# Decoder layer with self-attention, cross-attention and a ternary-weight feed-forward block

A Trainium2 kernel in raw Bass, and a series of changes to it. Each change is traced through the code, then its result is given.

The kernel runs three programs in turn: `setup` prepares the weights, `attention` computes self-attention and cross-attention, and `ffn` computes the feed-forward part from a DRAM scratch tensor. `attention` walks 32 groups of four batches as a software pipeline: each step runs a self slot (`x` is `slf`, `y` is `crs`) and a cross slot (`x` is `crs`, `y` is `slf`). In a slot, chain `y` computes scores, exponentials and values for group `att`, while chain `x` finishes the output projection of group `tail` and projects group `proj`. PE writes the PSUM banks `slf.bk` and `crs.bk`, ACT and DVE empty them, Pool computes low halves of float16 splits, and SP moves the data. Each engine runs its own instruction stream, and counted semaphores order the engines.

## The inputs

The reference program's inputs, by name, type and shape:

~~~text
x: float32 [128, 128, 256]
ctx_1024: float32 [128, 128, 256]
mask_1x1xSxS2_ik1: int32 [1, 1, 128, 128]
L0_attn_Wq: float32 [256, 256]
L0_attn_bq: float32 [256]
L0_attn_Wk: float32 [256, 256]
L0_attn_bk: float32 [256]
L0_attn_Wv: float32 [256, 256]
L0_attn_bv: float32 [256]
L0_attn_Wo: float32 [256, 256]
L0_attn_bo: float32 [256]
L0_xattn_wq_w: float32 [256, 256]
L0_xattn_wq_b: float32 [256]
L0_xattn_wk_w: float32 [256, 256]
L0_xattn_wk_b: float32 [256]
L0_xattn_wv_w: float32 [256, 256]
L0_xattn_wv_b: float32 [256]
L0_xattn_wo_w: float32 [256, 256]
L0_xattn_wo_b: float32 [256]
L0_ffn_W_fc: float32 [1024, 256]
L0_ffn_ln_w: float32 [1024]
L0_ffn_ln_b: float32 [1024]
L0_ffn_W_proj: float32 [256, 1024]
~~~

## The kernel

This version passes the check below. Parts that the changes do not touch are left out, as marked.

~~~python
from contextlib import ExitStack
import concourse.bass as bass
from concourse import mybir
F32, F16, BF16, I32 = mybir.dt.float32, mybir.dt.float16, mybir.dt.bfloat16, mybir.dt.int32
ALU = mybir.AluOpType
ACT = mybir.ActivationFunctionType
AX = mybir.AxisListType
P = 128
B, S, D = 128, 128, 256
H = 16
HD = D // H
F = 1024
G = 4
NG = B // G
T = G * S
KT = D // P
FT = F // P
PAIRS = H // 2
HALF = 64
STACK = 3 * HD
QUADS = H // 4
VW = 32
WS = 8.0
SHIFT = WS * WS
EXP_SCALE = 1.0 / (HD ** 0.5 * SHIFT)
LN_EPS = 1e-5
GAMMA_EPS = 1e-6
MASKED = 1e-9
NEG = -1e30
HI, LO = 0, 1
SPLITS = ((HI, HI), (LO, HI), (HI, LO))
SQ, SK, SV, SO, XQ, XK, XV, XO = range(8)
STACK_DMAS = 3 * FT
class Inputs:
    def __init__(self, x, ctx, mask, sWq, sbq, sWk, sbk, sWv, sbv, sWo, sbo,
                 xWq, xbq, xWk, xbk, xWv, xbv, xWo, xbo, Wfc, lnw, lnb, Wp):
        self.x, self.ctx, self.mask = x, ctx, mask
        self.weights = [sWq, sWk, sWv, sWo, xWq, xWk, xWv, xWo]
        self.qk_biases = [sbq, sbk, xbq, xbk]
        self.v_biases, self.o_biases = [sbv, xbv], [sbo, xbo]
        self.Wfc, self.lnw, self.lnb, self.Wp = Wfc, lnw, lnb, Wp
# ... lines 42 to 60 left out
def allocators(nc, stack, program):
    sb = lambda name, shape, dt=F32: stack.enter_context(nc.sbuf_tensor(name, shape, dt))
    ps = lambda name, shape, dt=F32: stack.enter_context(nc.psum_tensor(name, shape, dt))
    sem = lambda name: program.enter_context(nc.semaphore(name))
    return sb, ps, sem
def wait(engine, sem, count):
    if not isinstance(count, int) or count > 0:
        engine.wait_ge(sem, count)
def decoder_layer_kernel(nc, ins, out):
    x2_dram = nc.dram_tensor("x2_scratch", (B, S, D), F32, kind="Internal").ap()
    with ExitStack() as stack:
        sb, _, _ = allocators(nc, stack, stack)
        sh = Shared(sb)
        setup(nc, stack, ins, sh)
        attention(nc, stack, ins, sh, x2_dram)
        ffn(nc, stack, sh, x2_dram, out)
def setup(nc, program, ins, sh):
# ... lines 78 to 80 left out
    with ExitStack() as stack:
# ... lines 82 to 107 left out
        NSMALL = 4 + 2 + 2 + 1 + 1
        with nc.Block() as block:
            @block.sync
            def _(sp):
                for n, w in enumerate(ins.weights):
                    sp.dma_start(wnat[:, n], w.rearrange("(m p) i -> p m i", p=P)).then_inc(w_in, 16)
                for n, b in enumerate(ins.qk_biases):
                    sp.dma_start(bcol[:, n], b.rearrange("(m p) -> p m", p=P), allow_slow_non_contiguous=True).then_inc(small_in, 16)
                for n, b in enumerate(ins.v_biases):
                    sp.dma_start(bv_col[:, n * KT:(n + 1) * KT], b.rearrange("(m p) -> p m", p=P), allow_slow_non_contiguous=True).then_inc(small_in, 16)
                sp.dma_start(lnb_col[:, :], ins.lnb.rearrange("(t p) -> p t", p=P), allow_slow_non_contiguous=True).then_inc(small_in, 16)
# ... lines 119 to 136 left out
            def _(pool):
                for t in (ident, ident16, identb):
                    nc.gpsimd.memset(t[:, :], 0.0).then_inc(zeroed, 1)
                nc.gpsimd.memset(ones[:, :], 1.0).then_inc(zeroed, 1)
                nc.gpsimd.memset(mhalf[:, :], -0.5).then_inc(zeroed, 1)
                nc.gpsimd.memset(sh.eps[:, :], LN_EPS).then_inc(zeroed, 1)
                pool.wait_ge(zeroed, 6)
                for t in (ident, ident16, identb):
                    nc.gpsimd.affine_select(out=t[:, :], in_=t[:, :], compare_op=ALU.not_equal, fill=1.0,
                                            base=0, pattern=[[-1, P]], channel_multiplier=1).then_inc(consts, 1)
            @block.vector
            def _(dve):
                dve.wait_ge(total_done, 1)
                nc.vector.tensor_scalar(thr[:, :], bank[:, 7, 0:2], 1.0 / (F * D), GAMMA_EPS, ALU.mult, ALU.add).then_inc(gamma_done, 1)
                dve.wait_ge(gamma_done, 1)
                nc.vector.tensor_scalar(nthr[:, :], thr[:, :], -0.5, None, ALU.mult).then_inc(thr_done, 1)
# ... lines 153 to 157 left out
                for n in range(2):
                    dve.wait_ge(neg_done, n + 1)
                    nc.vector.scalar_tensor_tensor(fnat[:, n], fnat[:, n], thr[:, n:n + 1], neg[:, n],
                                                   ALU.is_gt, ALU.subtract).then_inc(tern_done, 1)
                for n in range(8):
                    dve.wait_ge(w_hi, n + 1)
                    nc.vector.scalar_tensor_tensor(WT[:, n, LO].rearrange("p k o -> p (k o)"), bank[:, n, :], WS,
                                                   WT[:, n, HI].rearrange("p k o -> p (k o)"),
                                                   ALU.mult, ALU.subtract).then_inc(w_lo, 1)
                dve.wait_ge(small_in, 16 * NSMALL)
                nc.vector.tensor_scalar(bcol[:, :, :], bcol[:, :, :], WS, None, ALU.mult).then_inc(scaled, 1)
# ... lines 169 to 178 left out
                for kt in range(KT):
                    dve.wait_ge(f_T, kt + 1)
                    nc.vector.tensor_copy(wfcT[:, kt].rearrange("p (a h) -> p a h", a=2), bank[:, 2 * kt:2 * kt + 2, :]).then_inc(f_out, 1)
                dve.wait_ge(f_T, KT + 1)
                nc.vector.tensor_copy(wpT[:, :, :].rearrange("p (a t) d -> p a (t d)", a=4), bank[:, 4:8, :]).then_inc(f_out, 1)
                nc.vector.tensor_copy(wpT32[:, :, :].rearrange("p (a t) d -> p a (t d)", a=4), bank[:, 4:8, :]).then_inc(f_out, 1)
                dve.wait_ge(c2_mm, 1)
                nc.vector.tensor_copy(c2B[:, :], bank[:, 0, 0:D]).then_inc(c2_done, 1)
                dve.wait_ge(bo_mm, 1)
                nc.vector.scalar_tensor_tensor(boB[:, :, :].rearrange("p n d -> p (n d)"), bank[:, 2, :], 1.0 / WS,
# ... lines 189 to 202 left out
                dve.wait_ge(m_T, 1)
                nc.vector.tensor_copy(maskcT[:, :], bank[:, 1, 0:S]).then_inc(m_out, 1)
                for n in range(G):
                    nc.vector.tensor_scalar(maskBT4[:, n], bank[:, 1, 0:S], NEG, None, ALU.mult).then_inc(m_out, 1)
            @block.tensor
            def _(pe):
                pe.wait_ge(consts, 3)
                pe.wait_ge(abs_done, 2)
                nc.tensor.matmul(bank[:, 7, 0:2], ones[:, :], asum[:, :], start=True, stop=True).then_inc(total_done, 1)
                pe.wait_ge(gamma_done, 1)
                pe.wait_ge(w_in, 16 * 8)
# ... lines 214 to 245 left out
                pe.wait_ge(mc_done, 1)
                nc.tensor.transpose(bank[:, 1, 0:S], maskc[:, :], ident[:, :]).then_inc(m_T, 1)
class Chain:
    def __init__(self, name, sb, ps, sem, first_weight, prob):
# ... lines 250 to 317 left out
def attention(nc, program, ins, sh, x2_dram):
# ... lines 319 to 321 left out
    with ExitStack() as stack:
        sb, ps, sem = allocators(nc, stack, program)
        prob = sb("prob", [P, 2, 4, T])
        slf = Chain("self", sb, ps, sem, 0, prob)
        crs = Chain("cross", sb, ps, sem, 4, prob)
        cin = sb("ctx_in", [P, G, D])
        cs = sb("ctx_s", [P, 2, G, D], F16)
# ... lines 329 to 339 left out
        def present(g):
            return g if not isinstance(g, int) or 0 <= g < NG else None
        def step(slot, i):
            slot(crs, slf, present(i - 1), present(i), present(i + 1), present(i))
            slot(slf, crs, present(i + 1), present(i - 1), present(i), present(i + 2))
        def steps(engine, slot):
            for i in range(-2, 2):
                step(slot, i)
            with engine.Fori(2, NG - 2) as i:
                step(slot, i)
            for i in range(NG - 2, NG + 1):
                step(slot, i)
        def out_bank(ch, qd):
            return ch.bk[:, 2, :] if qd == QUADS - 1 else (slf if ch.cross else crs).bk[:, 2 + qd % 2, :]
        def turned_bank(ch, qd):
            return ch.bk[:, 1, :] if qd == QUADS - 1 else (slf if ch.cross else crs).bk[:, (0, 1, 3)[qd], :]
        def stack_rows(sp, ch, g, block, heads):
            parts, done, count = ((slice(1, 3), ch.qk_hi, 4), (slice(0, 3, 2), ch.qk_lo, 2), (slice(1, 4, 2), ch.qk_lo, 4))[block]
            if not heads:
                return
            sp.wait_ge(done, 4 * g + count)
            for j in heads:
                rows, to = slice(HD * j, HD * j + HD), HALF * (j % 2) + HD * block
                sp.dma_start(ch.stk[to:to + HD, :, j // 2], ch.qk[rows, parts]).then_inc(ch.stacked, 16)
        EARLY = {slf: 3, crs: 4}
        def sp_slot(sp, y, x, att, tail, proj, norm):
            if x.cross and proj is not None and present(proj + 1) is not None:
                ctx_group = ctx_groups[proj + 1]
                sp.wait_ge(cs_lo, proj + 1)
                sp.dma_start(cin[:, :, :], ctx_group).then_inc(c_loaded, 16)
            early = EARLY[x]
            if proj is not None:
                stack_rows(sp, x, proj, 0, range(early))
            if att is not None:
                sp.wait_ge(y.mT_out, att + 1)
                for r in range(2):
                    sp.dma_start(y.stk[HALF * r + STACK:HALF * (r + 1), 0].rearrange("p a k t -> p (a k) t"),
                                 y.negmT[:, :].unsqueeze(1).broadcast_to([H, PAIRS, T])).then_inc(y.m_in, 16)
            if proj is not None:
                stack_rows(sp, x, proj, 0, range(early, FT))
                stack_rows(sp, x, proj, 1, range(FT))
                stack_rows(sp, x, proj, 2, range(FT))
                if not x.cross and present(proj + 1) is not None:
                    x_group = x_groups[proj + 1]
                    sp.wait_ge(slf.xb_ready, proj + 1)
                    sp.dma_start(slf.src[:, :, :], x_group).then_inc(slf.loaded, 16)
            if x.cross and tail is not None:
                x2_group = x2_groups[tail]
                sp.wait_ge(crs.y_ready, tail + 1)
                sp.dma_start(x2_group, crs.att[:, :, :]).then_inc(stored, 16)
        FIRST, LAST = slice(0, D - 4 * HD), slice(D - 4 * HD, D)
        def pool_slot(pool, y, x, att, tail, proj, norm):
            def deviations():
                if norm is not None:
                    pool.wait_ge(y.var_ready, norm + 1)
                    wait(pool, y.xn_ready, norm)
                    nc.gpsimd.tensor_tensor(y.rstd[:, :], y.ve[:, :], sh.mhalf[:, :], ALU.pow).then_inc(y.rstd_ready, 1)
            def lo(src, split, hi_ready, lo_ready, count, cols=slice(0, D)):
                pool.wait_ge(hi_ready, count)
                nc.gpsimd.tensor_tensor(split[:, LO, :, cols], src[:, :, cols], split[:, HI, :, cols],
                                        ALU.subtract).then_inc(lo_ready, 1)
            if tail is not None:
                lo(x.att, x.asp, x.as_hi, x.as_lo, 2 * tail + 2, LAST)
            if x.cross:
                deviations()
                if norm is not None:
                    lo(y.xn, y.xs, y.xs_hi, y.xs_lo, norm + 1)
            if tail is not None:
                pool.wait_ge(x.xb_ready, tail + 1)
                if not x.cross:
                    wait(pool, crs.xb_ready, tail)
                pool.wait_ge(x.op_out, tail + 1)
                y_out = crs.att if x.cross else crs.src
                nc.gpsimd.tensor_tensor(y_out[:, :, :], x.att[:, :, :], x.xb[:, :, :], ALU.add).then_inc(x.y_ready, 1)
# ... lines 414 to 425 left out
        def qk_bank(ch, n):
            return ch.bk[:, ch.pb + n % 2, :]
        def act_qk(act, ch, g, n):
            act.wait_ge(ch.qk_mm, 4 * g + n + 1)
            if n == 0:
                wait(act, ch.stacked, 16 * STACK_DMAS * g)
            act.activation(ch.qk[:, 1 + n // 2, n % 2], qk_bank(ch, n), ACT.Identity,
                           bias=sh.bcol[:, 2 * ch.which + n // 2, n % 2:n % 2 + 1]).then_inc(ch.qk_hi, 1)
        def act_slot(y, x, att, tail, proj, norm):
            act = nc.scalar
            def both(turned, hl, bank, ready, g):
                if g is not None:
                    act.wait_ge(turned, g + 1)
                    act.activation(hl[:, :].rearrange("p a k t -> p a (k t)"), x.bk[:, bank:bank + 2, :].bitcast(F16),
                                   ACT.Copy).then_inc(ready, 1)
            def split_context():
                if norm is not None:
                    act.wait_ge(c_loaded, 16 * norm + 16)
                    act.activation(cs[:, HI], cin[:, :, :], ACT.Copy).then_inc(cs_hi, 1)
            def split_norm():
                if norm is not None:
                    act.wait_ge(y.xn_ready, norm + 1)
                    act.activation(y.xs[:, HI], y.xn[:, :, :], ACT.Copy).then_inc(y.xs_hi, 1)
            def split_outputs(ch, g, quads, cols):
                if g is not None:
                    act.wait_ge(ch.ao_ready, 4 * g + quads)
                    act.activation(ch.asp[:, HI, :, cols], ch.att[:, :, cols], ACT.Copy).then_inc(ch.as_hi, 1)
            def tiles(*some):
                if proj is not None:
                    for n in some:
                        act_qk(act, x, proj, n)
            def values_out():
                if proj is not None:
                    for n in range(2):
                        act.wait_ge(x.v_mm, 2 * proj + n + 1)
                        act.activation(x.vals[:, 2 * n:2 * n + 2, :, 0:HD].rearrange("p b h d -> p (b h) d"),
                                       x.bk[:, x.pb + n, :].rearrange("p (a d) -> p a d", d=HD), ACT.Copy).then_inc(x.v_ready, 1)
            def products_out():
                if tail is not None:
                    act.wait_ge(x.op_mm, tail + 1)
                    act.activation(x.att[:, :, :].rearrange("p b d -> p (b d)"), x.bk[:, x.tb:x.tb + 2, :].rearrange("p a d -> p (a d)"),
                                   ACT.Copy, scale=1.0 / WS).then_inc(x.op_out, 1)
            if x.cross:
                both(x.xT_ready, x.xhl, x.pb, x.xhl_ready, proj)
                split_outputs(x, tail, 4, LAST)
                both(cT_ready, chl, x.tb, chl_ready, proj)
                tiles(0, 1)
                both(x.aT_ready, x.ahl, x.tb, x.ahl_ready, tail)
                tiles(2, 3)
            else:
                split_outputs(x, tail, 4, LAST)
                both(x.xT_ready, x.xhl, x.pb, x.xhl_ready, proj)
                both(x.aT_ready, x.ahl, x.tb, x.ahl_ready, tail)
                tiles(0, 1, 2, 3)
            if att is not None:
                if y.cross:
                    act.wait_ge(earg_ready, att + 1)
                    act.activation(ew[:, :, :].rearrange("p b h -> p (b h)"), earg[:, :], ACT.Exp, scale=HD ** -0.5).then_inc(ew_ready, 1)
                act.wait_ge(y.mT_ready, att + 1)
                wait(act, y.m_in, 32 * att)
                act.activation(y.negmT[:, :], y.bk[0:H, 0, 0:T // 2].bitcast(F16), ACT.Copy).then_inc(y.mT_out, 1)
            if x.cross:
                values_out()
                if att is None:
                    products_out()
            else:
                products_out()
                values_out()
            if att is not None:
                for n in range(H):
                    qd = n // 4
                    if n == 4 and x.cross:
                        products_out()
                    if n == 8 and y.cross:
                        split_context()
                    if n == (12 if y.cross else 8):
                        split_norm()
                    if n % 4 == 0 and qd > 1:
                        act.wait_ge(y.pv_done, 4 * att + qd - 1)
                    act.wait_ge(y.st_mm, 16 * att + n + 1)
                    act.activation(y.prob[:, qd % 2, n % 4], y.bk[:, n % 4, :], ACT.Exp, scale=EXP_SCALE).then_inc(y.exp_done, 1)
                act.wait_ge(y.pv_done, 4 * att + QUADS)
                act.wait_ge(y.o_out, 4 * att + QUADS - 1)
                act.activation(y.oT[:, QUADS - 1], out_bank(y, QUADS - 1), ACT.Copy).then_inc(y.o_out, 1)
            else:
                if y.cross:
                    split_context()
                split_norm()
            split_outputs(y, att, 3, FIRST)
        def dve_qk(dve, ch, g, n):
            dve.wait_ge(ch.qk_hi, 4 * g + n + 1)
            dve.scalar_tensor_tensor(ch.qk[:, 3 * (n // 2), n % 2], qk_bank(ch, n),
                                     sh.bcol[:, 2 * ch.which + n // 2, n % 2:n % 2 + 1],
                                     ch.qk[:, 1 + n // 2, n % 2], ALU.add, ALU.subtract).then_inc(ch.qk_lo, 1)
        def dve_max(dve, ch, g, m):
            dve.wait_ge(ch.s_mm, 8 * g + m + 1)
            o = 2 * (m % 2)
            dve.tensor_reduce(ch.mx[:, 8 * m:8 * m + 8].rearrange("p (j r) -> p r j", r=2),
                              ch.bk[:, o:o + 2, :].rearrange("p r (j k) -> p r j k", j=4), AX.X, ALU.max).then_inc(ch.max_done, 1)
        def dve_normalise(dve, ch, g, qd):
            dve.wait_ge(ch.oT_ready, 4 * g + qd + 1)
            o = turned_bank(ch, qd).rearrange("p (b h c) -> p b h c", b=G, h=4)[:, :, :, 0:HD + 1]
            if qd == 0:
                if ch.cross:
                    wait(dve, stored, 16 * g)
                else:
                    wait(dve, ch.y_ready, g)
            if ch.cross:
                if qd == 0:
                    dve.wait_ge(ue_ready, 2 * g + 2)
                    dve.wait_ge(ecnt_ready, g + 1)
                dve.tensor_tensor(total[:, qd], o, ue[:, :, 4 * qd:4 * qd + 4, :], ALU.add).then_inc(ch.den_ready, 1)
                dve.wait_ge(ch.den_ready, 4 * g + qd + 1)
                o = total[:, qd]
            num, den = o[:, :, :, 0:HD], o[:, :, :, HD]
            dve.reciprocal(ch.rec[:, qd].rearrange("p (b h) -> p b h", b=G), den).then_inc(ch.rec_ready, 1)
            dve.wait_ge(ch.rec_ready, 4 * g + qd + 1)
            dve.tensor_tensor(ch.att[:, :, qd * 4 * HD:(qd + 1) * 4 * HD].rearrange("p b (h d) -> p b h d", d=HD), num,
                              ch.rec[:, qd].rearrange("p (b h) -> p b h", b=G).unsqueeze(3).broadcast_to([P, G, 4, HD]),
                              ALU.mult).then_inc(ch.ao_ready, 1)
        def dve_slot(y, x, att, tail, proj, norm):
            dve = nc.vector
            def maxima(*eights):
                if att is not None:
                    for m in eights:
                        dve_max(dve, y, att, m)
            def tiles(*some):
                if proj is not None:
                    for n in some:
                        dve_qk(dve, x, proj, n)
            maxima(0)
            if tail is not None:
                dve_normalise(dve, x, tail, QUADS - 1)
            maxima(1, 2, 3)
            if x.cross:
                tiles(0)
                maxima(4)
                tiles(1)
                maxima(5, 6, 7)
            else:
                maxima(4)
                tiles(0)
                maxima(5)
                tiles(1)
                maxima(6, 7)
            if att is not None:
                dve.wait_ge(y.max_done, 8 * att + 8)
                if y.cross:
                    dve.tensor_scalar(y.negm[:, :], y.mx[:, :], sh.mfloor[:, :], -1.0 / SHIFT, ALU.max, ALU.mult).then_inc(y.negm_ready, 1)
                    dve.wait_ge(y.negm_ready, att + 1)
                    dve.tensor_scalar(earg[:, :], y.negm[:, :], 0.0, MASKED * HD ** 0.5, ALU.min, ALU.add).then_inc(earg_ready, 1)
                else:
                    dve.tensor_scalar(y.negm[:, :], y.mx[:, :], -1.0 / SHIFT, None, ALU.mult).then_inc(y.negm_ready, 1)
            tiles(2, 3)
            if att is not None and y.cross:
                dve.wait_ge(ew_ready, att + 1)
                dve.tensor_scalar(ue[:, :, :, HD], ew[:, :, :], sh.cntW[:, :], None, ALU.mult).then_inc(ecnt_ready, 1)
                for n in range(2):
                    dve.wait_ge(u_mm, 2 * att + n + 1)
                    dve.tensor_tensor(ue[:, 2 * n:2 * n + 2, :, 0:HD].rearrange("p b h d -> p (b h) d"),
                                      y.bk[:, 2 + n, :].rearrange("p (a d) -> p a d", d=HD),
                                      ew[:, 2 * n:2 * n + 2].rearrange("p b h -> p (b h)").unsqueeze(2).broadcast_to([P, 2 * H, HD]),
                                      ALU.mult).then_inc(ue_ready, 1)
            if norm is not None:
                if y.cross:
                    dve.wait_ge(slf.y_ready, norm + 1)
                else:
                    dve.wait_ge(slf.loaded, 16 * norm + 16)
                for b in range(G):
                    dve.bn_stats(y.stats[:, b], y.src[:, b]).then_inc(y.stats_done, 1)
# ... lines 596 to 608 left out
            if att is not None:
# ... lines 610 to 614 left out
                dve_normalise(dve, y, att, QUADS - 2)
        def tile_product(ch, bank, w, tile, moving):
            for n, (a, wp) in enumerate(SPLITS):
                for kt in range(KT):
                    last = nc.tensor.matmul(ch.bk[:, bank, :], sh.WT[:, w, wp, kt, tile * P:(tile + 1) * P], moving[:, a, kt, :],
                                            start=(n == 0 and kt == 0), stop=(n == 2 and kt == KT - 1))
            return last
        def token_product(ch, bank, w, b, tokens):
            for n, (a, wp) in enumerate(SPLITS):
                for kt in range(KT):
                    last = nc.tensor.matmul(ch.bk[:, bank, (b % 2) * D:(b % 2 + 1) * D], tokens[:, a, kt, b * S:(b + 1) * S],
                                            sh.WT[:, w, wp, kt, :], start=(n == 0 and kt == 0), stop=(n == 2 and kt == KT - 1))
            return last
        def turn_split(ch, bank, split):
            for part in (HI, LO):
                out = ch.bk[:, bank + part, :].bitcast(F16)
                for kt in range(KT):
                    for b in range(G):
                        at = kt * T + b * S
                        last = nc.tensor.transpose(out[:, at:at + S], split[:, part, b, kt * P:(kt + 1) * P], sh.ident16[:, :])
            return last
        def pe_scores(pe, ch, g, m):
            b, eight = divmod(m, 2)
            if m == 0:
                pe.wait_ge(ch.stacked, 16 * STACK_DMAS * (g + 1))
                pe.wait_ge(ch.v_ready, 2 * g + 2)
                wait(pe, ch.op_out, g)
            if m > 1:
                pe.wait_ge(ch.max_done, 8 * g + m - 1)
# ... lines 644 to 652 left out
        def pe_shifted(pe, ch, g, n):
            if n == 0:
                pe.wait_ge(ch.m_in, 32 * (g + 1))
            if n in (2, 3) and ch.cross:
                pe.wait_ge(ue_ready, 2 * g + n - 1)
            if n > 3:
                pe.wait_ge(ch.exp_done, 16 * g + n - 3)
            if ch.cross:
                pe.matmul(ch.bk[:, n % 4, :], sh.identb[:, :], sh.maskBT4[:, :, :], start=True, stop=False, skip_group_check=True)
            rows = slice(HALF * (n % 2), HALF * (n % 2 + 1))
            for b in range(G):
                last = pe.matmul(ch.bk[:, n % 4, b * S:(b + 1) * S], ch.stk[rows, 1, n // 2 % 4, n // 8, b * S:(b + 1) * S],
                                 ch.stk[rows, 0, n // 2 % 4, n // 8, b * S:(b + 1) * S], start=not ch.cross, stop=True, skip_group_check=True)
            last.then_inc(ch.st_mm, 1)
        def pe_values(pe, ch, g, qd):
            pe.wait_ge(ch.exp_done, 16 * g + 4 * qd + 4)
            if qd == 2:
                pe.wait_ge(ch.o_out, 4 * g + 1)
            for b in range(G):
                for jq in range(4):
                    last = pe.matmul(out_bank(ch, qd)[32 * jq:32 * jq + VW, b * S:(b + 1) * S], ch.vals[:, b, 4 * qd + jq, :],
                                     ch.prob[:, qd % 2, jq, b * S:(b + 1) * S], start=True, stop=True, skip_group_check=True)
            last.then_inc(ch.pv_done, 1)
        def pe_turn_outputs(pe, ch, g, qd):
            pe.wait_ge(ch.o_out, 4 * g + qd + 1)
            for b in range(G):
                last = pe.transpose(turned_bank(ch, qd)[:, b * S:(b + 1) * S], ch.oT[:, qd, b * S:(b + 1) * S], sh.ident[:, :])
            last.then_inc(ch.oT_ready, 1)
        def pe_slot(y, x, att, tail, proj, norm):
            pe = nc.tensor
            other = chl if x.cross else x.xhl
            def scores(*eights):
                if att is not None:
                    for m in eights:
                        if m == 1 and tail is not None:
                            pe.wait_ge(x.ao_ready, 4 * tail + 3)
                        pe_scores(pe, y, att, m)
            def tiles(*some):
                if proj is not None:
                    for n in some:
                        if n > 1:
                            pe.wait_ge(x.qk_lo, 4 * proj + n - 1)
                        tile_product(x, x.pb + n % 2, (x.wq, x.wk)[n // 2], n % 2, other if n > 1 else x.xhl).then_inc(x.qk_mm, 1)
            def values():
                if proj is not None:
                    for b in range(G):
                        if b % 2 == 0:
                            pe.wait_ge(x.qk_lo, 4 * proj + 3 + b // 2)
                        last = token_product(x, x.pb + b // 2, x.wv, b, other)
                        if b % 2:
                            last.then_inc(x.v_mm, 1)
            def products(*batches):
                if tail is not None:
                    if 0 in batches:
                        pe.wait_ge(x.ahl_ready, tail + 1)
                    for b in batches:
                        last = token_product(x, x.tb + b // 2, x.wo, b, x.ahl)
                        if b == G - 1:
                            last.then_inc(x.op_mm, 1)
            def turn_input():
                pe.wait_ge(x.xs_lo, proj + 1)
                turn_split(x, x.pb, x.xs).then_inc(x.xT_ready, 1)
            def turn_att():
                if tail is not None:
                    pe.wait_ge(x.as_lo, 2 * tail + 2)
                    turn_split(x, x.tb, x.asp).then_inc(x.aT_ready, 1)
            def turn_maxima():
                if att is not None:
                    pe.wait_ge(y.negm_ready, att + 1)
                    for b in range(G):
                        last = pe.transpose(y.bk[0:H, 0, b * S // 2:(b + 1) * S // 2].bitcast(F16), y.negm[:, b * H:(b + 1) * H], sh.ident16[:, :])
                    last.then_inc(y.mT_ready, 1)
            scores(0)
            if tail is not None:
                pe_turn_outputs(pe, x, tail, QUADS - 1)
            if x.cross:
                if proj is not None:
                    turn_input()
                scores(1)
                scores(2)
                if proj is not None:
                    pe.wait_ge(cs_lo, proj + 1)
                    if tail is not None:
                        pe.wait_ge(x.ao_ready, 4 * tail + 4)
                    turn_split(x, x.tb, cs).then_inc(cT_ready, 1)
                scores(3)
                if proj is not None:
                    pe.wait_ge(x.xhl_ready, proj + 1)
                tiles(0)
                scores(4)
                tiles(1)
                scores(5)
                if proj is not None:
                    pe.wait_ge(chl_ready, proj + 1)
                turn_att()
                tiles(2)
                scores(6)
                tiles(3)
                scores(7)
                products(0, 1)
                turn_maxima()
                products(2)
                values()
                if att is None:
                    products(3)
            else:
                scores(1, 2)
                if proj is not None:
                    if tail is not None:
                        pe.wait_ge(x.ao_ready, 4 * tail + 4)
                    turn_input()
                scores(3, 4)
                turn_att()
                if proj is not None:
                    pe.wait_ge(x.xhl_ready, proj + 1)
                tiles(0)
                scores(5)
                tiles(1)
                scores(6)
                tiles(2)
                scores(7)
                tiles(3)
                products(0, 1)
                turn_maxima()
                products(2, 3)
                values()
            if att is not None and y.cross:
                for b in range(G):
                    last = pe.matmul(y.bk[:, 2 + b // 2, (b % 2) * D:(b % 2 + 1) * D], sh.maskcT[:, :],
                                     y.vals[:, b, :, 0:HD], start=True, stop=True)
                    if b % 2:
                        last.then_inc(u_mm, 1)
            if att is not None:
                for qd in range(QUADS):
                    for n in range(4 * qd, 4 * qd + 4):
                        pe_shifted(pe, y, att, n)
                        if n == 3 and x.cross:
                            products(3)
                    if qd == 1:
                        if proj is not None:
                            pe.wait_ge(x.qk_lo, 4 * proj + 4)
                            pe.wait_ge(x.v_ready, 2 * proj + 2)
                    if qd == (2 if x.cross else 1) and tail is not None:
                        pe.wait_ge(x.op_out, tail + 1)
                    if qd > 0:
                        pe_values(pe, y, att, qd - 1)
                    if qd > 1:
                        pe_turn_outputs(pe, y, att, qd - 2)
                pe_values(pe, y, att, QUADS - 1)
                pe_turn_outputs(pe, y, att, QUADS - 2)
                pe.wait_ge(y.ao_ready, 4 * att + 2)
        with nc.Block() as block:
            @block.sync
            def _(sp):
                sp.dma_start(slf.src[:, :, :], x_groups[0]).then_inc(slf.loaded, 16)
                sp.dma_start(cin[:, :, :], ctx_groups[0]).then_inc(c_loaded, 16)
                sp.wait_ge(primed, 8)
                steps(sp, lambda *a: sp_slot(sp, *a))
                sp.wait_ge(stored, 16 * NG)
            @block.gpsimd
            def _(pool):
                for ch in (slf, crs):
                    nc.gpsimd.memset(ch.vals[:, :, :, :], 0.0).then_inc(primed, 1)
                    nc.gpsimd.memset(ch.stk[:, 1], 0.0).then_inc(primed, 1)
                for r in range(2):
                    pool.wait_ge(primed, 4 + 2 * r)
                    for ch in (slf, crs):
                        nc.gpsimd.affine_select(out=ch.stk[:, 1], in_=ch.stk[:, 1], compare_op=ALU.not_equal, fill=SHIFT,
                                                base=-(HALF * r + STACK + r), pattern=[[-2, FT // 2], [-FT, KT], [0, T]],
                                                channel_multiplier=1).then_inc(primed, 1)
                for ch in (slf, crs):
                    nc.gpsimd.memset(ch.vals[:, :, :, HD:HD + 1], WS).then_inc(primed, 1)
                steps(pool, lambda *a: pool_slot(pool, *a))
            @block.scalar
            def _(act):
                act.wait_ge(primed, 10)
                steps(act, act_slot)
            @block.vector
            def _(dve):
                steps(dve, dve_slot)
            @block.tensor
            def _(pe):
                steps(pe, pe_slot)
def ffn(nc, program, sh, x2_dram, out):
    x2_groups = x2_dram.rearrange("(n b) s d -> n s b d", b=G)
    out_groups = out.rearrange("(n b) s d -> n s b d", b=G)
    BODY = 2 * G
    HF = F // 2
    with ExitStack() as stack:
# ... lines 842 to 875 left out
        def here(k):
            return not isinstance(k, int) or 0 <= k < B
        def steps(engine, body):
            for i in (-1, 0):
                body(i)
            with engine.Fori(1, B // BODY - 2) as i:
                body(i)
            for i in range(B // BODY - 2, B // BODY + 1):
                body(i)
        def sp_body(sp, i):
            for half in range(2):
                s = 2 * i + half
                if here(4 * s - 4):
                    out_group = out_groups[s - 1]
                    sp.wait_ge(y_ready, 4 * s)
                    sp.dma_start(out_group, y[:, 1 - half]).then_inc(stored[1 - half], 16)
                if here(4 * s) and here(4 * s + 8):
                    x2_group = x2_groups[s + 2]
                    sp.wait_ge(xc_ready, s + 1)
                    sp.dma_start(src[:, half], x2_group).then_inc(loaded[half], 16)
# ... lines 896 to 925 left out
        def act_body(i):
            act = nc.scalar
            for u in range(BODY):
# ... lines 929 to 933 left out
                if here(k - 1):
                    act.wait_ge(cenT_ready, k)
                    act.activation(chl[:, (u - 1) % 2, HI].rearrange("p (a t) s -> p a (t s)", a=2), cbk[:, :, :], ACT.Copy).then_inc(chi_ready, 1)
                if u % 2 == 0 and here(k + 2):
                    act.wait_ge(xT_ready, pair + 2)
                    act.activation(xhl[:, (u // 2 + 1) % 2, HI], xbk[:, :, :], ACT.Copy).then_inc(xhi_ready, 1)
                if here(k - 2):
                    v = (u - 2) % BODY
# ... lines 942 to 951 left out
        def dve_body(i):
            dve = nc.vector
            for u in range(BODY):
# ... lines 955 to 965 left out
                if here(k):
# ... lines 967 to 974 left out
                    dve.scalar_tensor_tensor(cen[:, u % 2], hid[:, u % 2], hmv[:, u, 0:1], sh.lnwB[:, :],
                                             ALU.subtract, ALU.mult).then_inc(cen_ready, 1)
                if here(k - 1):
                    dve.wait_ge(chi_ready, k)
                    dve.tensor_tensor(chl[:, (u - 1) % 2, LO].rearrange("p (a t) s -> p a (t s)", a=2), cbk[:, :, :],
                                      chl[:, (u - 1) % 2, HI].rearrange("p (a t) s -> p a (t s)", a=2), ALU.subtract).then_inc(clo_ready, 1)
                if u % 2 == 0 and here(k + 2):
                    dve.wait_ge(xhi_ready, pair + 2)
                    r = (u // 2 + 1) % 2
                    dve.tensor_tensor(xhl[:, r, LO], xbk[:, :, :], xhl[:, r, HI], ALU.subtract).then_inc(xlo_ready, 1)
                if c > 1 and here(4 * n + 4):
                    if c == 2:
# ... lines 987 to 989 left out
        def pe_body(i):
            pe = nc.tensor
            for u in range(BODY):
# ... lines 993 to 1009 left out
                if u % 2 == 0 and here(k + 2):
                    pe.wait_ge(xn_ready, pair + 2)
                    first = (u + 2) % G
                    for kt in range(KT):
                        for b in range(2):
                            last = pe.transpose(xbk[:, kt, b * S:(b + 1) * S], xn[:, first + b, kt * P:(kt + 1) * P], sh.ident[:, :])
                    last.then_inc(xT_ready, 1)
                if here(k - 2):
                    pe.wait_ge(clo_ready, k - 1)
# ... lines 1019 to 1026 left out
            def _(sp):
                for n in range(2):
                    sp.dma_start(src[:, n], x2_groups[n]).then_inc(loaded[n], 16)
                steps(sp, lambda i: sp_body(sp, i))
                for n in range(2):
                    sp.wait_ge(stored[n], 16 * (NG // 2))
            @block.gpsimd
            def _(pool):
                steps(pool, pool_body)
            @block.scalar
            def _(act):
                steps(act, act_body)
            @block.vector
            def _(dve):
                steps(dve, dve_body)
            @block.tensor
            def _(pe):
                steps(pe, pe_body)
INPUTS = ("x", "ctx_1024", "mask_1x1xSxS2_ik1",
# ... lines 1046 to 1048 left out
def kernel(**inputs):
# ... lines 1050 to 1054 left out
    for name in INPUTS:
        a = np.ascontiguousarray(inputs[name])
        arrays["in_" + name] = a
        aps.append(nc.dram_tensor("in_" + name, a.shape, mybir.dt.from_np(a.dtype), kind="ExternalInput").ap())
    out = nc.dram_tensor("out_0", (B, S, D), F32, kind="ExternalOutput").ap()
# ... lines 1060 to 1063 left out
~~~

## The check

Each version is built for the chip and then run in the instruction-level simulator with its race detector on. The run must end, and the outputs must be finite and agree with the reference within bounds. A version can fail by a data race (a PSUM bank conflict among them), a semaphore race, a deadlock, NaN or inf, wrong values, a read of memory that it has not written, or a refusal by the build. The simulator fills memory that was never written with NaN and refuses most reads of bytes that still belong to an earlier tile.

## Change 1, to the kernel above

~~~diff
--- before.py
+++ after.py
@@ -361,7 +361,7 @@
             for j in heads:
                 rows, to = slice(HD * j, HD * j + HD), HALF * (j % 2) + HD * block
                 sp.dma_start(ch.stk[to:to + HD, :, j // 2], ch.qk[rows, parts]).then_inc(ch.stacked, 16)
-        EARLY = {slf: 3, crs: 4}
+        EARLY = {slf: 3, crs: 3}
         def sp_slot(sp, y, x, att, tail, proj, norm):
             if x.cross and proj is not None and present(proj + 1) is not None:
                 ctx_group = ctx_groups[proj + 1]
@@ -465,16 +465,14 @@
                     act.wait_ge(x.op_mm, tail + 1)
                     act.activation(x.att[:, :, :].rearrange("p b d -> p (b d)"), x.bk[:, x.tb:x.tb + 2, :].rearrange("p a d -> p (a d)"),
                                    ACT.Copy, scale=1.0 / WS).then_inc(x.op_out, 1)
+            split_outputs(x, tail, 4, LAST)
+            both(x.xT_ready, x.xhl, x.pb, x.xhl_ready, proj)
             if x.cross:
-                both(x.xT_ready, x.xhl, x.pb, x.xhl_ready, proj)
-                split_outputs(x, tail, 4, LAST)
                 both(cT_ready, chl, x.tb, chl_ready, proj)
                 tiles(0, 1)
                 both(x.aT_ready, x.ahl, x.tb, x.ahl_ready, tail)
                 tiles(2, 3)
             else:
-                split_outputs(x, tail, 4, LAST)
-                both(x.xT_ready, x.xhl, x.pb, x.xhl_ready, proj)
                 both(x.aT_ready, x.ahl, x.tb, x.ahl_ready, tail)
                 tiles(0, 1, 2, 3)
             if att is not None:
@@ -722,13 +720,12 @@
                     for b in range(G):
                         last = pe.transpose(y.bk[0:H, 0, b * S // 2:(b + 1) * S // 2].bitcast(F16), y.negm[:, b * H:(b + 1) * H], sh.ident16[:, :])
                     last.then_inc(y.mT_ready, 1)
-            scores(0)
+            scores(0, 1)
             if tail is not None:
                 pe_turn_outputs(pe, x, tail, QUADS - 1)
             if x.cross:
                 if proj is not None:
                     turn_input()
-                scores(1)
                 scores(2)
                 if proj is not None:
                     pe.wait_ge(cs_lo, proj + 1)
@@ -751,12 +748,11 @@
                 scores(7)
                 products(0, 1)
                 turn_maxima()
-                products(2)
                 values()
                 if att is None:
-                    products(3)
+                    products(2, 3)
             else:
-                scores(1, 2)
+                scores(2)
                 if proj is not None:
                     if tail is not None:
                         pe.wait_ge(x.ao_ready, 4 * tail + 4)
@@ -792,8 +788,8 @@
                         if proj is not None:
                             pe.wait_ge(x.qk_lo, 4 * proj + 4)
                             pe.wait_ge(x.v_ready, 2 * proj + 2)
-                    if qd == (2 if x.cross else 1) and tail is not None:
-                        pe.wait_ge(x.op_out, tail + 1)
+                        if tail is not None:
+                            pe.wait_ge(x.op_out, tail + 1)
                     if qd > 0:
                         pe_values(pe, y, att, qd - 1)
                     if qd > 1:
~~~

The change hoists `split_outputs` and the `x.xhl` copy above `act_slot`'s branch, issues `scores(1)` with `scores(0)`, regroups the cross slot's `products` calls, and lowers `EARLY[crs]`. Two things are to be checked: whether `split_outputs` can wait on `ao_ready` before the `x.xhl` copy without a cycle, and whether all four `products` batches are written before `op_mm` rises in every cross slot.

`split_outputs(x, tail, 4, LAST)` waits for `ao_ready` `4 * tail + 4`, which DVE raises in `dve_normalise(dve, x, tail, QUADS - 1)`. DVE needs `scores(0, 1)` and `pe_turn_outputs(pe, x, tail, QUADS - 1)` from PE. Their waits, on `stacked`, `v_ready`, `op_out`, `ao_ready` `4 * tail + 3` and `o_out`, are met by work of the slot before. None needs this slot's ACT copies, so there is no cycle.

In the cross slot PE issues `products(0, 1)`, and `products(2, 3)` only under `if att is None`. With `att` set, the quad loop still has only `products(3)` after `n == 3`. Batch 3 fills columns 256 to 511 of bank `x.tb + 1` and raises `op_mm`. Batch 2, columns 0 to 255, has no product. By the Trainium skill's PSUM page, a starting matmul clears written bits and not data, so those columns keep the float16 LO transposes from `turn_att`. `products_out` copies both banks as float32. For tails 0 to 29 the third batch of the group is wrong.

Verdict: it gives wrong values.

Result: the version gave wrong values.

~~~text
output 0 (128, 128, 256): relative error 2.652e-01 (under 2e-2 is asked for); farthest at (82, 9, 102): -72.9411392211914 for 12.476329803466797
~~~

## Change 2, to the kernel above

~~~diff
--- before.py
+++ after.py
@@ -361,7 +361,7 @@
             for j in heads:
                 rows, to = slice(HD * j, HD * j + HD), HALF * (j % 2) + HD * block
                 sp.dma_start(ch.stk[to:to + HD, :, j // 2], ch.qk[rows, parts]).then_inc(ch.stacked, 16)
-        EARLY = {slf: 3, crs: 4}
+        EARLY = {slf: 3, crs: 3}
         def sp_slot(sp, y, x, att, tail, proj, norm):
             if x.cross and proj is not None and present(proj + 1) is not None:
                 ctx_group = ctx_groups[proj + 1]
@@ -465,16 +465,14 @@
                     act.wait_ge(x.op_mm, tail + 1)
                     act.activation(x.att[:, :, :].rearrange("p b d -> p (b d)"), x.bk[:, x.tb:x.tb + 2, :].rearrange("p a d -> p (a d)"),
                                    ACT.Copy, scale=1.0 / WS).then_inc(x.op_out, 1)
+            split_outputs(x, tail, 4, LAST)
+            both(x.xT_ready, x.xhl, x.pb, x.xhl_ready, proj)
             if x.cross:
-                both(x.xT_ready, x.xhl, x.pb, x.xhl_ready, proj)
-                split_outputs(x, tail, 4, LAST)
                 both(cT_ready, chl, x.tb, chl_ready, proj)
                 tiles(0, 1)
                 both(x.aT_ready, x.ahl, x.tb, x.ahl_ready, tail)
                 tiles(2, 3)
             else:
-                split_outputs(x, tail, 4, LAST)
-                both(x.xT_ready, x.xhl, x.pb, x.xhl_ready, proj)
                 both(x.aT_ready, x.ahl, x.tb, x.ahl_ready, tail)
                 tiles(0, 1, 2, 3)
             if att is not None:
@@ -722,13 +720,12 @@
                     for b in range(G):
                         last = pe.transpose(y.bk[0:H, 0, b * S // 2:(b + 1) * S // 2].bitcast(F16), y.negm[:, b * H:(b + 1) * H], sh.ident16[:, :])
                     last.then_inc(y.mT_ready, 1)
-            scores(0)
+            scores(0, 1)
             if tail is not None:
                 pe_turn_outputs(pe, x, tail, QUADS - 1)
             if x.cross:
                 if proj is not None:
                     turn_input()
-                scores(1)
                 scores(2)
                 if proj is not None:
                     pe.wait_ge(cs_lo, proj + 1)
@@ -751,12 +748,11 @@
                 scores(7)
                 products(0, 1)
                 turn_maxima()
-                products(2)
                 values()
                 if att is None:
-                    products(3)
+                    products(2, 3)
             else:
-                scores(1, 2)
+                scores(2)
                 if proj is not None:
                     if tail is not None:
                         pe.wait_ge(x.ao_ready, 4 * tail + 4)
@@ -786,14 +782,14 @@
                 for qd in range(QUADS):
                     for n in range(4 * qd, 4 * qd + 4):
                         pe_shifted(pe, y, att, n)
-                        if n == 3 and x.cross:
-                            products(3)
+                    if qd == 0 and x.cross:
+                        products(2, 3)
                     if qd == 1:
                         if proj is not None:
                             pe.wait_ge(x.qk_lo, 4 * proj + 4)
                             pe.wait_ge(x.v_ready, 2 * proj + 2)
-                    if qd == (2 if x.cross else 1) and tail is not None:
-                        pe.wait_ge(x.op_out, tail + 1)
+                        if tail is not None:
+                            pe.wait_ge(x.op_out, tail + 1)
                     if qd > 0:
                         pe_values(pe, y, att, qd - 1)
                     if qd > 1:
~~~

The change hoists `split_outputs` and the `x.xhl` copy above `act_slot`'s branch, pairs `scores(1)` with `scores(0)`, groups `products(2, 3)` after the first quad, and moves the cross `op_out` wait to `qd == 1`. Two things are to be checked: whether `products(2, 3)` and `products_out` precede that wait without a cycle, and whether `scores(1)` overwrites only `y.bk` banks already read.

In a cross slot with `att` set, PE issues `products(0, 1)`, then `pe_shifted` 0 to 3, which wait for no `exp_done`, then `products(2, 3)`, so `op_mm` reaches `tail + 1`. `pe_shifted` 4 to 7 wait for `exp_done` up to `16 * g + 4`. ACT runs exponentials 0 to 3 on `st_mm` alone and then `products_out`, which needs only `op_mm` and raises `op_out`. The wait at `qd == 1` follows all of this, without a cycle. In a self slot the batches and `products_out` precede both loops.

`dve_max` reads eight 1 from `y.bk` banks 2 and 3. In the slot before, `out_bank` used these for quads 0 to 2, and each `pe_turn_outputs` waited for `o_out`. Bank 3 then took turned quad 2; DVE's read of it raises `ao_ready` to `4 * tail + 3`, the count awaited at `m == 1`. Projection and product reads end under `v_ready` `2 * g + 2` and `op_out` `g`, awaited at `m == 0`. `pe_turn_outputs(pe, x, tail, QUADS - 1)`, now behind eight 1, writes `x.bk` and not `y.bk`.

Verdict: it passes the check.

Result: the version passed the check.

## Change 3, on top of change 2

~~~diff
--- before.py
+++ after.py
@@ -720,7 +720,7 @@
                     for b in range(G):
                         last = pe.transpose(y.bk[0:H, 0, b * S // 2:(b + 1) * S // 2].bitcast(F16), y.negm[:, b * H:(b + 1) * H], sh.ident16[:, :])
                     last.then_inc(y.mT_ready, 1)
-            scores(0, 1)
+            scores(0)
             if tail is not None:
                 pe_turn_outputs(pe, x, tail, QUADS - 1)
             if x.cross:
~~~

The change replaces `scores(0, 1)` with `scores(0)` at the head of the score sequence in `pe_slot` and leaves the later `scores` calls as they are. Two things are to be checked: whether the wait on `x.ao_ready` still precedes the first score write to `y.bk` banks 2 and 3, and whether `s_mm` reaches every count that `dve_max` waits for.

`pe.wait_ge(x.ao_ready, 4 * tail + 3)` stands under `if m == 1 and tail is not None:`. The cross branch goes on with `scores(2)` and the self branch with `scores(2)`, then `scores(3, 4)`. No call passes `m` 1, so that wait never runs, and eight 3 becomes the first score for `y.bk` banks 2 and 3.

`dve_max` waits for `s_mm` `8 * g + m + 1`, one count per eight. For `slf` at `att` 0, in the cross slot of `i = -1`, eight 0 gives `s_mm` 1 and `maxima(0)` gives `max_done` 1. That releases eight 2, whose banks are 0 and 1, and `s_mm` becomes 2. DVE's `maxima(1, 2, 3)` takes this 2 as eight 1 and reads banks 2 and 3.

Nothing in the chain has written them: `tail` was None, and the self branch fences `turn_input()` by `ao_ready` `4 * tail + 4`, the read of turned quad 3 in bank 1, so `x.pb` is the pair 0 and 1. The bytes still belong to setup's `bank`, indexed through bank 7. The missing eighth `s_mm` would stall DVE later, at eight 7.

Verdict: it reads memory that it has not written, or goes out of bounds.

Result: the version read memory that it had not written, or went out of bounds.

~~~text
RuntimeError: Attempt to read data for psum tensor self_bk (id: 2) accessed memory that's potentially conflicting with
  - setup_bank (line 63, 
~~~
